# Deep interest network inference with gated attention over a behaviour sequence

A Trainium2 kernel in raw Bass, and a series of changes to it. Each change is traced through the code, then its result is given.

The kernel scores a batch of `B` samples, held as `TILES` tiles of 128, against `S` behaviour ids per sample. In each step the Pool queue gathers embedding rows into one half of `rows`, the tensor engine transposes and projects them in chunks of 8 tiles, and the scalar and vector engines form `featT`, `prodT` and the first-layer values. Two batch-normalised gates follow, each with statistics from `bn_stats`, a cross-partition matmul and a sigmoid; the resulting scores weight the rows, which are summed into `interest`. After the loop a three-layer network turns `interest` and the query into the output. In the loop the ordering between engines and DMA queues comes from hand-written semaphores, most of whose targets are computed from the step and chunk numbers.

## The inputs

The reference program's inputs, by name, type and shape:

~~~text
r_x: int32 [16384, 201]
L0_rec_emb: float32 [100001, 64]
L0_rec_au_W1: float32 [256, 32]
L0_rec_au_b1: float32 [32]
L0_rec_au_a1: float32 [1]
L0_rec_au_W2: float32 [32, 16]
L0_rec_au_b2: float32 [16]
L0_rec_au_a2: float32 [1]
L0_rec_au_W3: float32 [16, 1]
L0_rec_au_b3: float32 [1]
L0_rec_mlp_W1: float32 [128, 64]
L0_rec_mlp_b1: float32 [64]
L0_rec_mlp_W2: float32 [64, 32]
L0_rec_mlp_b2: float32 [32]
L0_rec_mlp_W3: float32 [32, 1]
L0_rec_mlp_b3: float32 [1]
~~~

## The kernel

This version passes the check below.

~~~python
from contextlib import ExitStack
import numpy as np
import concourse.bass as bass
from concourse import mybir
F32 = mybir.dt.float32
I32 = mybir.dt.int32
ALU = mybir.AluOpType
ACT = mybir.ActivationFunctionType
P = 128
EPS = 1e-9
COLS = 512
CHUNK_TILES = 8
LOOKAHEAD = 2
def din_kernel(nc, ids, emb, au_W1, au_b1, au_a1, au_W2, au_b2, au_a2, au_W3, au_b3,
               mlp_W1, mlp_b1, mlp_W2, mlp_b2, mlp_W3, mlp_b3, identity, same32, same16, out):
    V, D = emb.shape
    B = out.shape[0] * out.shape[1]
    S = ids.shape[0] - 1 - LOOKAHEAD
    TILES = B // P
    H1 = au_W1.shape[1]
    H2 = au_W2.shape[1]
    M1 = mlp_W1.shape[1]
    M2 = mlp_W2.shape[1]
    CHUNKS = TILES // CHUNK_TILES
    PAIRS = CHUNK_TILES // 2
    K1 = CHUNKS // 2
    K2 = K1 // 2
    N1 = K1 * COLS
    N2 = K2 * COLS
    WIDE = 2 * COLS
    RING = 3
    UNBIAS = float(B) / float(B - 1)
    assert 2 * D == P and 4 * H1 == P and 8 * H2 == P and S % 2 == 0
    with ExitStack() as ctx:
        def sb(name, shape, dt=F32):
            return ctx.enter_context(nc.sbuf_tensor(name, shape, dt))
        def ps(name, shape):
            return ctx.enter_context(nc.psum_tensor(name, shape, F32))
        def sem(name):
            return ctx.enter_context(nc.semaphore(name))
        masked_emb = nc.dram_tensor("masked_emb", (V, D), F32, kind="Internal").ap()
        rows = sb("rows", [P, 2, TILES, D])
        queryT = sb("queryT", [P, CHUNKS * COLS])
        query_part = sb("query_part", [P, N1])
        interest = sb("interest", [P, TILES, D])
        hidden = sb("hidden", [P, N1])
        gate1 = sb("gate1", [P, N1])
        z1 = hidden
        z2 = hidden[:, 0:N2]
        gate2 = hidden[:, N2:2 * N2]
        featT = sb("featT", [P, RING, COLS])
        prodT = sb("prodT", [P, RING, COLS])
        ids_raw = sb("ids_raw", [P, 2, TILES], I32)
        ids_ok = sb("ids_ok", [P, 2, TILES], I32)
        query_ids = sb("query_ids", [P, 2, TILES], I32)
        ident = sb("ident", [P, P])
        same1 = sb("same1", [P, P])
        same2 = sb("same2", [P, P])
        wparts = sb("wparts", [P, 4, 2 * H1])
        w_query = sb("w_query", [P, 2 * H1])
        w_row = sb("w_row", [P, 2 * H1])
        w_prod = wparts[:, 3, :]
        w2 = sb("w2", [P, 4 * H2])
        w3 = sb("w3", [P, 8])
        b1 = sb("b1", [P, 1])
        b2 = sb("b2", [P, 1])
        b3 = sb("b3", [P, 1])
        alphas = sb("alphas", [P, 2])
        one_minus = sb("one_minus", [P, 2])
        eps = sb("eps", [P, 1])
        zero_row = sb("zero_row", [1, D])
        stats1 = sb("stats1", [P, K1, 6])
        stats2 = sb("stats2", [P, K2, 6])
        moments = sb("moments", [P, 2, 2])
        offset = sb("offset", [P, 2])
        spread = sb("spread", [P, 2])
        std = sb("std", [P, 2])
        rstd = sb("rstd", [P, 2])
        shift = sb("shift", [P, 2])
        m_w1i = sb("m_w1i", [P, 2 * M1])
        m_w1q = sb("m_w1q", [P, 2 * M1])
        m_w2 = sb("m_w2", [P, 2 * M2])
        m_w3 = sb("m_w3", [2 * M2, 2])
        m_b1 = sb("m_b1", [P, 1])
        m_b2 = sb("m_b2", [2 * M2, 1])
        m_b3 = sb("m_b3", [P, 1])
        result = sb("result", [P, TILES])
        def mlp_h2(c):
            return (hidden if c < K1 else gate1)[0:2 * M2, (c % K1) * COLS:(c % K1 + 1) * COLS]
        turned = ps("turned", [P, 2, COLS])
        z1_ps = ps("z1_ps", [P, 2, COLS])
        z2_ps = ps("z2_ps", [P, 2, COLS])
        stat_ps = ps("stat_ps", [P, COLS])
        score_ps = ps("score_ps", [P, COLS])
        mean_ps = [stat_ps[:, 0:1], stat_ps[:, 2:3]]
        var_ps = [stat_ps[:, 1:2], stat_ps[:, 3:4]]
        consts_loaded = sem("consts_loaded")
        cleared = sem("cleared")
        zero_ready = sem("zero_ready")
        table_ready = sem("table_ready")
        weights_ready = sem("weights_ready")
        query_ids_loaded = sem("query_ids_loaded")
        query_ids_ready = sem("query_ids_ready")
        query_rows = sem("query_rows")
        query_turned = sem("query_turned")
        queryT_ready = sem("queryT_ready")
        query_projected = sem("query_projected")
        query_part_ready = sem("query_part_ready")
        z2_stats_seen = sem("z2_stats_seen")
        ids_loaded = [sem(f"ids_loaded{p}") for p in range(2)]
        ids_ready = sem("ids_ready")
        rows_free = sem("rows_free")
        gather_begun = sem("gather_begun")
        gathered = [[sem(f"gathered{p}_{c}") for c in range(CHUNKS)] for p in range(2)]
        chunk_turned = sem("chunk_turned")
        chunk_copied = sem("chunk_copied")
        chunk_times_query = sem("chunk_times_query")
        chunk_projected = sem("chunk_projected")
        z1_ready = sem("z1_ready")
        z1_stats = sem("z1_stats")
        moments_ready = [sem(f"moments_ready{n}") for n in (1, 2)]
        mean_ready = [sem(f"mean_ready{n}") for n in (1, 2)]
        offset_ready = [sem(f"offset_ready{n}") for n in (1, 2)]
        spread_ready = [sem(f"spread_ready{n}") for n in (1, 2)]
        var_ready = [sem(f"var_ready{n}") for n in (1, 2)]
        std_ready = [sem(f"std_ready{n}") for n in (1, 2)]
        rstd_ready = [sem(f"rstd_ready{n}") for n in (1, 2)]
        shift_ready = [sem(f"shift_ready{n}") for n in (1, 2)]
        sigmoid_done = [sem(f"sigmoid_done{n}") for n in (1, 2)]
        gate_ready = [sem(f"gate_ready{n}") for n in (1, 2)]
        h_ready = [sem(f"h_ready{n}") for n in (1, 2)]
        z2_projected = sem("z2_projected")
        z2_ready = sem("z2_ready")
        z2_stats = sem("z2_stats")
        scores_in_psum = sem("scores_in_psum")
        score_ready = sem("score_ready")
        weighted = sem("weighted")
        interest_cleared = sem("interest_cleared")
        interest_done = sem("interest_done")
        int_turned = sem("int_turned")
        int_copied = sem("int_copied")
        mlp1_done = sem("mlp1_done")
        mlp1_relu = sem("mlp1_relu")
        mlp2_done = sem("mlp2_done")
        mlp2_relu = sem("mlp2_relu")
        logits_done = sem("logits_done")
        result_ready = sem("result_ready")
        stored = sem("stored")
        block = ctx.enter_context(nc.Block())
        def column(v):
            return v.rearrange("(p a) -> p a", a=1)
        n_consts = 0
        @block.sync
        def _(sp):
            nonlocal n_consts
            def const(dst, src):
                nonlocal n_consts
                sp.dma_start(dst, src).then_inc(consts_loaded, 16)
                n_consts += 1
            sp.dma_start(query_ids[:, 0, :], ids[S]).then_inc(query_ids_loaded, 16)
            for s in range(2):
                sp.dma_start(ids_raw[:, s, :], ids[s]).then_inc(ids_loaded[s], 16)
            const(ident[:, :], identity)
            const(same1[:, :], same32)
            const(same2[:, :], same16)
            with nc.allow_non_contiguous_dma(reason="biases, one value in a partition"):
                for n in range(4):
                    const(b1[n * H1:(n + 1) * H1, :], column(au_b1))
                for n in range(8):
                    const(b2[n * H2:(n + 1) * H2, :], column(au_b2))
                const(b3[:, :], column(au_b3).to_broadcast([P, 1]))
                const(alphas[:, 0:1], column(au_a1).to_broadcast([P, 1]))
                const(alphas[:, 1:2], column(au_a2).to_broadcast([P, 1]))
                for par in range(2):
                    const(m_b1[par * M1:(par + 1) * M1, :], column(mlp_b1))
                    const(m_b2[par * M2:(par + 1) * M2, :], column(mlp_b2))
                const(m_b3[:, :], column(mlp_b3).to_broadcast([P, 1]))
                sp.wait_ge(cleared, 1)
                for par in range(2):
                    q = slice(par * D, (par + 1) * D)
                    const(wparts[q, :, par * H1:(par + 1) * H1], au_W1.rearrange("(k d) c -> d k c", d=D))
                    const(m_w1i[q, par * M1:(par + 1) * M1], mlp_W1[0:D, :])
                    const(m_w1q[q, par * M1:(par + 1) * M1], mlp_W1[D:2 * D, :])
                    const(m_w2[par * M1:(par + 1) * M1, par * M2:(par + 1) * M2], mlp_W2)
                    const(m_w3[par * M2:(par + 1) * M2, par:par + 1], mlp_W3)
                for n in range(4):
                    const(w2[n * H1:(n + 1) * H1, n * H2:(n + 1) * H2], au_W2)
                for n in range(8):
                    const(w3[n * H2:(n + 1) * H2, n:n + 1], au_W3)
            with sp.Fori(0, S // 2) as i:
                for par in range(2):
                    sp.wait_ge(ids_ready, 2 * i + par + 1)
                    sp.dma_start(ids_raw[:, par, :], ids[2 * i + par + LOOKAHEAD]).then_inc(ids_loaded[par], 16)
            sp.wait_ge(result_ready, 1)
            sp.dma_start(out, result[:, :]).then_inc(stored, 16)
            sp.wait_ge(stored, 16)
            for par in range(2):
                sp.wait_ge(ids_loaded[par], 16 * (S // 2 + 1))
        @block.gpsimd
        def _(pool):
            pool.wait_ge(query_ids_ready, 1)
            for t in range(TILES):
                pool.indirect_dma_start(interest[:, t, :], None, emb,
                                        bass.IndirectOffsetOnAxis(query_ids[:, 1, t:t + 1], 0)
                                        ).then_inc(query_rows, 16)
            pool.wait_ge(table_ready, 32)
            with nc.Fori(0, S // 2, engines=[mybir.EngineType.Pool], hint_back_edge=True) as i:
                for par in range(2):
                    pool.wait_ge(rows_free, 2 * i + par + 1)
                    pool.wait_ge(ids_ready, 2 * i + par + 1)
                    pool.sem_inc(gather_begun, 1)
                    for t in range(TILES):
                        pool.indirect_dma_start(rows[:, par, t, :], None, masked_emb,
                                                bass.IndirectOffsetOnAxis(ids_ok[:, par, t:t + 1], 0)
                                                ).then_inc(gathered[par][t // CHUNK_TILES], 16)
        @block.tensor
        def _(pe):
            pe.wait_ge(consts_loaded, 16 * n_consts)
            pe.wait_ge(query_rows, 16 * TILES)
            def turn(src, c):
                for r in range(PAIRS):
                    last = pe.transpose(turned[:, c % 2, r * P:(r + 1) * P],
                                        src[:, 2 * r:2 * r + 2, :].rearrange("p t d -> p (t d)"), ident[:, :])
                return last
            def chunk_rows(x, c):
                return x[:, CHUNK_TILES * c:CHUNK_TILES * (c + 1), :]
            def query_projection(c):
                pe.wait_ge(queryT_ready, c + 1)
                if c == 0:
                    pe.wait_ge(weights_ready, 2)
                if c % 2 == 0 and c >= 4:
                    pe.wait_ge(query_part_ready, c // 2 - 1)
                g = c % 2
                mm = pe.matmul(z1_ps[g * D:(g + 1) * D, (c // 2) % 2, :], w_query[:, :],
                               queryT[:, c * COLS:(c + 1) * COLS], start=True, stop=True)
                if g:
                    mm.then_inc(query_projected, 1)
            for c in range(CHUNKS):
                if c >= 2:
                    pe.wait_ge(queryT_ready, c - 1)
                turn(chunk_rows(interest, c), c).then_inc(query_turned, 1)
                if c >= 1:
                    query_projection(c - 1)
            query_projection(CHUNKS - 1)
            pe.wait_ge(query_part_ready, K1)
            def step(i, par):
                s = 2 * i + par
                def projection(c):
                    pe.wait_ge(chunk_copied, s * CHUNKS + c + 1)
                    g = c % 2
                    if g == 0 and c >= 4:
                        pe.wait_ge(z1_ready, s * K1 + c // 2 - 1)
                    z = z1_ps[g * D:(g + 1) * D, (c // 2) % 2, :]
                    pe.matmul(z, w_row[:, :], featT[:, c % RING, :], start=True, stop=False)
                    pe.wait_ge(chunk_times_query, s * CHUNKS + c + 1)
                    pe.matmul(z, w_prod, prodT[:, c % RING, :], start=False, stop=True
                              ).then_inc(chunk_projected, 1)
                for c in range(CHUNKS):
                    pe.wait_ge(gathered[par][c], (i + 1) * (16 * CHUNK_TILES))
                    if c >= 2:
                        pe.wait_ge(chunk_times_query, s * CHUNKS + c - 1)
                    turn(chunk_rows(rows[:, par, :, :], c), c).then_inc(chunk_turned, 1)
                    if c >= 1:
                        projection(c - 1)
                projection(CHUNKS - 1)
                def batch_statistics(n, same):
                    pe.wait_ge(moments_ready[n], s + 1)
                    pe.matmul(mean_ps[n], same, moments[:, n, 0:1], start=True, stop=True
                              ).then_inc(mean_ready[n], 1)
                    pe.wait_ge(spread_ready[n], s + 1)
                    pe.matmul(var_ps[n], same, spread[:, n:n + 1], start=True, stop=True
                              ).then_inc(var_ready[n], 1)
                batch_statistics(0, same1[:, :])
                for k in range(K1):
                    if k % 2 == 0 and k >= 4:
                        pe.wait_ge(z2_ready, s * K2 + k // 2 - 1)
                    pe.wait_ge(h_ready[0], s * K1 + k + 1)
                    half = k % 2
                    mm = pe.matmul(z2_ps[half * D:(half + 1) * D, (k // 2) % 2, :], w2[:, :],
                                   gate1[:, k * COLS:(k + 1) * COLS], start=True, stop=True)
                    if half:
                        mm.then_inc(z2_projected, 1)
                batch_statistics(1, same2[:, :])
                for n in range(N2 // P):
                    if n % PAIRS == 0:
                        pe.wait_ge(h_ready[1], s * K2 + n // PAIRS + 1)
                    j, r = n // PAIRS, n % PAIRS
                    dst = score_ps[:, 32 * j:32 * j + 32].rearrange("p (h r a) -> p r h a", r=PAIRS, a=2)[:, r]
                    mm = pe.matmul(dst, gate2[:, n * P:(n + 1) * P], w3[:, :], start=True, stop=True)
                mm.then_inc(scores_in_psum, 1)
            with pe.Fori(0, S // 2) as i:
                for par in range(2):
                    step(i, par)
            def mlp1(c):
                if c >= 2:
                    pe.wait_ge(mlp1_relu, c - 1)
                z = z1_ps[:, c % 2, :]
                pe.matmul(z, m_w1q[:, :], queryT[:, c * COLS:(c + 1) * COLS], start=True, stop=False)
                pe.wait_ge(int_copied, c + 1)
                pe.matmul(z, m_w1i[:, :], featT[:, c % RING, :], start=False, stop=True).then_inc(mlp1_done, 1)
            def mlp2(c):
                if c >= 1:
                    pe.wait_ge(mlp2_relu, c)
                pe.wait_ge(mlp1_relu, c + 1)
                pe.matmul(stat_ps[0:2 * M2, :], m_w2[:, :], prodT[:, c % RING, :],
                          start=True, stop=True).then_inc(mlp2_done, 1)
            def logits(c):
                pe.wait_ge(mlp2_relu, c + 1)
                for r in range(PAIRS):
                    t = CHUNK_TILES * c + 2 * r
                    last = pe.matmul(score_ps[:, t:t + 2], mlp_h2(c)[:, r * P:(r + 1) * P], m_w3[:, :],
                                     start=True, stop=True)
                return last
            for c in range(CHUNKS + 2):
                if c < CHUNKS:
                    if c >= 2:
                        pe.wait_ge(int_copied, c - 1)
                    pe.wait_ge(interest_done, (S - 1) * CHUNKS + c + 1)
                    turn(chunk_rows(interest, c), c).then_inc(int_turned, 1)
                if 0 <= c - 1 < CHUNKS:
                    mlp1(c - 1)
                if c >= 2:
                    mlp2(c - 2)
                if c == CHUNKS:
                    pe.wait_ge(weighted, S * CHUNKS)
                if c >= CHUNKS:
                    for n in range((c - CHUNKS) * (CHUNKS - 2), min((c - CHUNKS + 1) * (CHUNKS - 2), CHUNKS)):
                        mm = logits(n)
            mm.then_inc(logits_done, 1)
        @block.scalar
        def _(act):
            act.dma_start(masked_emb[1:V, :].rearrange("(a b) d -> a (b d)", a=32),
                          emb[1:V, :].rearrange("(a b) d -> a (b d)", a=32)).then_inc(table_ready, 16)
            act.wait_ge(zero_ready, 1)
            act.dma_start(masked_emb[0:1, :], zero_row[:, :]).then_inc(table_ready, 16)
            for c in range(CHUNKS):
                act.wait_ge(query_turned, c + 1)
                act.activation(queryT[:, c * COLS:(c + 1) * COLS], turned[:, c % 2, :], ACT.Copy
                               ).then_inc(queryT_ready, 1)
            def step(i, par):
                s = 2 * i + par
                for c in range(CHUNKS):
                    act.wait_ge(chunk_turned, s * CHUNKS + c + 1)
                    if c >= RING:
                        act.wait_ge(chunk_projected, s * CHUNKS + c - RING + 1)
                    act.activation(featT[:, c % RING, :], turned[:, c % 2, :], ACT.Copy
                                   ).then_inc(chunk_copied, 1)
                def gates(n, z, gate, width):
                    count = width // WIDE
                    act.wait_ge(var_ready[n], s + 1)
                    act.activation(std[:, n:n + 1], var_ps[n], ACT.Sqrt, bias=eps[:, :], scale=UNBIAS
                                   ).then_inc(std_ready[n], 1)
                    act.wait_ge(shift_ready[n], s + 1)
                    def sigmoid(w):
                        q = slice(w * WIDE, (w + 1) * WIDE)
                        act.activation(gate[:, q], z[:, q], ACT.Sigmoid, bias=shift[:, n:n + 1],
                                       scale=rstd[:, n:n + 1]).then_inc(sigmoid_done[n], 1)
                    sigmoid(0)
                    for k in range(width // COLS):
                        q = slice(k * COLS, (k + 1) * COLS)
                        if k % (WIDE // COLS) == 0:
                            w = k // (WIDE // COLS)
                            if w + 1 < count:
                                sigmoid(w + 1)
                            act.wait_ge(sigmoid_done[n], s * count + w + 1)
                        if k >= 2:
                            act.wait_ge(h_ready[n], s * (width // COLS) + k - 1)
                        act.activation(turned[:, k % 2, :], gate[:, q], ACT.Identity, bias=alphas[:, n:n + 1],
                                       scale=one_minus[:, n:n + 1]).then_inc(gate_ready[n], 1)
                gates(0, z1, gate1, N1)
                for j in range(K2):
                    act.wait_ge(z2_projected, s * K2 + j + 1)
                    act.activation(z2[:, j * COLS:(j + 1) * COLS], z2_ps[:, j % 2, :], ACT.Identity,
                                   bias=b2[:, :]).then_inc(z2_ready, 1)
                gates(1, z2, gate2, N2)
                act.wait_ge(scores_in_psum, s + 1)
                act.activation(score_ps[:, 0:TILES], score_ps[:, 0:TILES], ACT.Identity, bias=b3[:, :]
                               ).then_inc(score_ready, 1)
            with act.Fori(0, S // 2) as i:
                for par in range(2):
                    step(i, par)
            for c in range(CHUNKS + 2):
                if c < CHUNKS:
                    act.wait_ge(int_turned, c + 1)
                    if c >= RING:
                        act.wait_ge(mlp1_done, c - RING + 1)
                    act.activation(featT[:, c % RING, :], turned[:, c % 2, :], ACT.Copy
                                   ).then_inc(int_copied, 1)
                if c >= 2:
                    act.wait_ge(mlp2_done, c - 1)
                    act.activation(mlp_h2(c - 2), stat_ps[0:2 * M2, :], ACT.Relu, bias=m_b2[:, :]
                                   ).then_inc(mlp2_relu, 1)
                if 0 <= c - 1 < CHUNKS:
                    act.wait_ge(mlp1_done, c)
                    if c - 1 >= RING:
                        act.wait_ge(mlp2_done, c - RING)
                    act.activation(prodT[:, (c - 1) % RING, :], z1_ps[:, (c - 1) % 2, :], ACT.Relu,
                                   bias=m_b1[:, :]).then_inc(mlp1_relu, 1)
            act.wait_ge(logits_done, 1)
            act.activation(result[:, :], score_ps[:, 0:TILES], ACT.Sigmoid, bias=m_b3[:, :]
                           ).then_inc(result_ready, 1)
        @block.vector
        def _(dve):
            def clamp(dst, src):
                return dve.tensor_scalar(dst, src, 0, V - 1, ALU.max, ALU.min)
            dve.wait_ge(query_ids_loaded, 16)
            clamp(query_ids[:, 1, :], query_ids[:, 0, :]).then_inc(query_ids_ready, 1)
            dve.memset(zero_row[:, :], 0.0).then_inc(zero_ready, 1)
            dve.sem_inc(rows_free, 2)
            for w in (wparts, m_w1i, m_w1q, m_w2, m_w3, w2, w3):
                m = dve.memset(w[:], 0.0)
            m.then_inc(cleared, 1)
            dve.memset(eps[:, :], EPS)
            for s in range(2):
                dve.wait_ge(ids_loaded[s], 16)
                clamp(ids_ok[:, s, :], ids_raw[:, s, :]).then_inc(ids_ready, 1)
            dve.wait_ge(consts_loaded, 16 * n_consts)
            dve.tensor_tensor(w_query[:, :], wparts[:, 0, :], wparts[:, 2, :], ALU.add).then_inc(weights_ready, 1)
            dve.tensor_tensor(w_row[:, :], wparts[:, 1, :], wparts[:, 2, :], ALU.subtract).then_inc(weights_ready, 1)
            dve.tensor_scalar(one_minus[:, :], alphas[:, :], -1.0, 1.0, ALU.mult, ALU.add).then_inc(weights_ready, 1)
            for k in range(K1):
                dve.wait_ge(query_projected, k + 1)
                dve.tensor_scalar(query_part[:, k * COLS:(k + 1) * COLS], z1_ps[:, k % 2, :], b1[:, :], None,
                                  ALU.add).then_inc(query_part_ready, 1)
            dve.memset(interest[:], 0.0).then_inc(interest_cleared, 1)
            def step(i, par):
                s = 2 * i + par
                def bank(k):
                    q = slice(k * COLS, (k + 1) * COLS)
                    dve.wait_ge(chunk_projected, s * CHUNKS + 2 * k + 2)
                    if k == 0:
                        dve.wait_ge(query_part_ready, K1)
                    dve.tensor_tensor(z1[:, q], z1_ps[:, k % 2, :], query_part[:, q], ALU.add
                                      ).then_inc(z1_ready, 1)
                    if k >= 1:
                        bank_statistics(k - 1)
                def bank_statistics(k):
                    dve.wait_ge(z1_ready, s * K1 + k + 1)
                    dve.bn_stats(stats1[:, k, :], z1[:, k * COLS:(k + 1) * COLS]).then_inc(z1_stats, 1)
                for c in range(CHUNKS):
                    dve.wait_ge(chunk_copied, s * CHUNKS + c + 1)
                    if c >= RING:
                        dve.wait_ge(chunk_projected, s * CHUNKS + c - RING + 1)
                    dve.tensor_tensor(prodT[:, c % RING, :], turned[:, c % 2, :],
                                      queryT[:, c * COLS:(c + 1) * COLS], ALU.mult
                                      ).then_inc(chunk_times_query, 1)
                    if c >= 3 and c % 2 == 1:
                        bank((c - 3) // 2)
                bank(K1 - 1)
                bank_statistics(K1 - 1)
                def statistics(n, stats):
                    dve.bn_aggr(moments[:, n, :], stats[:].rearrange("p k x -> p (k x)")
                                ).then_inc(moments_ready[n], 1)
                    dve.wait_ge(mean_ready[n], s + 1)
                    dve.tensor_tensor(offset[:, n:n + 1], moments[:, n, 0:1], mean_ps[n], ALU.subtract
                                      ).then_inc(offset_ready[n], 1)
                    dve.wait_ge(offset_ready[n], s + 1)
                    dve.scalar_tensor_tensor(spread[:, n:n + 1], offset[:, n:n + 1], offset[:, n:n + 1],
                                             moments[:, n, 1:2], ALU.mult, ALU.add).then_inc(spread_ready[n], 1)
                    dve.wait_ge(std_ready[n], s + 1)
                    dve.reciprocal(rstd[:, n:n + 1], std[:, n:n + 1]).then_inc(rstd_ready[n], 1)
                    dve.wait_ge(rstd_ready[n], s + 1)
                    dve.scalar_tensor_tensor(shift[:, n:n + 1], mean_ps[n], -1.0, rstd[:, n:n + 1],
                                             ALU.mult, ALU.mult).then_inc(shift_ready[n], 1)
                def gated(n, z, gate, width):
                    for k in range(width // COLS):
                        q = slice(k * COLS, (k + 1) * COLS)
                        dve.wait_ge(gate_ready[n], s * (width // COLS) + k + 1)
                        dve.tensor_tensor(gate[:, q], turned[:, k % 2, :], z[:, q], ALU.mult
                                          ).then_inc(h_ready[n], 1)
                dve.wait_ge(ids_loaded[par], (i + 2) * 16)
                dve.wait_ge(z1_stats, s * K1 + K1)
                clamp(ids_ok[:, par, :], ids_raw[:, par, :]).then_inc(ids_ready, 1)
                statistics(0, stats1)
                gated(0, z1, gate1, N1)
                for j in range(K2):
                    dve.wait_ge(z2_ready, s * K2 + j + 1)
                    dve.bn_stats(stats2[:, j, :], z2[:, j * COLS:(j + 1) * COLS]).then_inc(z2_stats, 1)
                dve.wait_ge(z2_stats, s * K2 + K2)
                dve.sem_inc(z2_stats_seen, 1)
                statistics(1, stats2)
                gated(1, z2, gate2, N2)
                def add_chunk(c):
                    t = slice(c * CHUNK_TILES, (c + 1) * CHUNK_TILES)
                    if c == 0:
                        dve.wait_ge(interest_cleared, 1)
                    dve.wait_ge(weighted, s * CHUNKS + c + 1)
                    dve.tensor_tensor(interest[:, t, :], interest[:, t, :],
                                      z2_ps[:, c % 2, :].rearrange("p (t d) -> p t d", d=D), ALU.add
                                      ).then_inc(interest_done, 1)
                dve.wait_ge(score_ready, s + 1)
                for c in range(CHUNKS):
                    t = slice(c * CHUNK_TILES, (c + 1) * CHUNK_TILES)
                    if c >= 2:
                        dve.wait_ge(interest_done, s * CHUNKS + c - 1)
                    dve.tensor_tensor(z2_ps[:, c % 2, :].rearrange("p (t d) -> p t d", d=D),
                                      rows[:, par, t, :],
                                      score_ps[:, t].rearrange("p (t a) -> p t a", a=1
                                                               ).to_broadcast([P, CHUNK_TILES, D]),
                                      ALU.mult).then_inc(weighted, 1)
                    if c >= 1:
                        add_chunk(c - 1)
                add_chunk(CHUNKS - 1)
                dve.sem_inc(rows_free, 1)
            with dve.Fori(0, S // 2) as i:
                for par in range(2):
                    step(i, par)
def kernel(**inputs):
    from concourse import bacc
    from concourse.bass_utils import run_bass_kernel_spmd
    x = np.asarray(inputs["r_x"])
    batch, width = x.shape
    ids = np.zeros((width + LOOKAHEAD, P, batch // P), x.dtype)
    ids[:width] = x.T.reshape(width, P, batch // P)
    p = np.arange(P)
    arrays = {"ids": ids}
    for name in ("emb", "au_W1", "au_b1", "au_a1", "au_W2", "au_b2", "au_a2", "au_W3", "au_b3",
                 "mlp_W1", "mlp_b1", "mlp_W2", "mlp_b2", "mlp_W3", "mlp_b3"):
        arrays[name] = np.ascontiguousarray(inputs["L0_rec_" + name])
    h1, h2 = arrays["au_W2"].shape
    arrays["identity"] = np.eye(P, dtype=np.float32)
    arrays["same32"] = (p[:, None] % h1 == p[None, :] % h1).astype(np.float32) * np.float32(h1 / P)
    arrays["same16"] = (p[:, None] % h2 == p[None, :] % h2).astype(np.float32) * np.float32(h2 / P)
    nc = bacc.Bacc("TRN2", target_bir_lowering=False, num_devices=1)
    args = {n: nc.dram_tensor(n, a.shape, mybir.dt.from_np(a.dtype), kind="ExternalInput").ap()
            for n, a in arrays.items()}
    args["out"] = nc.dram_tensor("out", (P, batch // P), F32, kind="ExternalOutput").ap()
    din_kernel(nc, **args)
    got = run_bass_kernel_spmd(nc, [arrays], core_ids=[0])
    return got.results[0]["out"].reshape(batch)
~~~

## The check

Each version is built for the chip and then run in the instruction-level simulator with its race detector on. The run must end, and the outputs must be finite and agree with the reference within bounds. A version can fail by a data race (a PSUM bank conflict among them), a semaphore race, a deadlock, NaN or inf, wrong values, a read of memory that it has not written, or a refusal by the build. The simulator fills memory that was never written with NaN and refuses most reads of bytes that still belong to an earlier tile.

## Change 1, to the kernel above

~~~diff
--- before.py
+++ after.py
@@ -422,7 +422,7 @@
                 dve.wait_ge(query_projected, k + 1)
                 dve.tensor_scalar(query_part[:, k * COLS:(k + 1) * COLS], z1_ps[:, k % 2, :], b1[:, :], None,
                                   ALU.add).then_inc(query_part_ready, 1)
-            dve.memset(interest[:], 0.0).then_inc(interest_cleared, 1)
+            dve.memset(interest[:], 0.0).then_inc(rows_free, 2)
             def step(i, par):
                 s = 2 * i + par
                 def bank(k):
@@ -438,7 +438,7 @@
                     dve.wait_ge(z1_ready, s * K1 + k + 1)
                     dve.bn_stats(stats1[:, k, :], z1[:, k * COLS:(k + 1) * COLS]).then_inc(z1_stats, 1)
                 for c in range(CHUNKS):
-                    dve.wait_ge(chunk_copied, s * CHUNKS + c + 1)
+                    dve.wait_ge(chunk_turned, s * CHUNKS + c + 1)
                     if c >= RING:
                         dve.wait_ge(chunk_projected, s * CHUNKS + c - RING + 1)
                     dve.tensor_tensor(prodT[:, c % RING, :], turned[:, c % 2, :],
~~~

The change makes the memset of `interest` increment `rows_free` by 2 instead of `interest_cleared`, and lets the `prodT` product wait on `chunk_turned` instead of `chunk_copied`. Two things are to be checked: whether the gathers' wait on `rows_free` and `add_chunk`'s wait on `interest_cleared` each pass once the work they guard is done, and whether the `featT` copy and the `prodT` product access each `turned` bank at separate times.

`dve.sem_inc(rows_free, 2)` already raises `rows_free` to 2, and the memset of `interest` now makes it 4 before step 0. Pool's targets for `i = 1` are 3 and 4, so they no longer stand for finished steps. `interest_cleared` has no increment left, so `dve.wait_ge(interest_cleared, 1)` in `add_chunk(0)` cannot pass. Both faults act late in step 0: the early gathers still need `ids_ready` at 3, raised by the clamp after all chunks, and `add_chunk(0)` comes after the scores.

Chunk 0 of step 0 comes earlier. `turn` raises `chunk_turned` to 1, and both the scalar engine and the vector engine now wait for exactly that value. One then reads `turned[:, 0, :]` into `featT`, the other reads the same slice into `prodT`. The slice is 512 fp32, 2048 bytes: one whole bank over all 128 partitions. No line makes either wait for the other.

The Trainium skill's PSUM page counts two engines reading one bank and quadrant together as a collision, which returns wrong data. The two reads race.

Verdict: it fails with a data race.

Result: the version failed with a data race.

~~~text
PsumBankConflict: PSUM bank conflict (core 0): Activation READ(turned) and the earlier DVE READ(turned) both use PSUM bank 0, partitions 0-31, and nothing orders them: the earlier instruction is DVE instruction #25 and engine Activation is only synchronized with DVE instructions through #23. Two engines may not access one 2048-byte PSUM bank within the same 32-partition quadrant at the same time, reads included and whether or not their bytes overlap (here partitions 0-127 on DVE and 0-127 on Activation): the bank is one single-ported RAM per partition and the hardware does not arbitrate. On trn2 the NEFF runs to completion and NRT reports TRAINIUM_NC_ERROR_TYPE_PSUM_COLLISION (NRT_EXEC_COMPLETED_WITH_ERR, code 1004), a colliding read can return corrupted data and a colliding Activation or DVE write is mostly dropped; measured for every pairing of a PE write, an Activation read or write and a DVE read or write in one block, clean across quadrants and across banks. Order the two with a semaphore wait, or put them on different banks. (neuron-cc's scheduler fences such pairs, in a pass concourse does not run; Tile serializes the accesses to each PSUM bank.)
[cut]
~~~

## Change 2, to the kernel above

~~~diff
--- before.py
+++ after.py
@@ -10,6 +10,7 @@
 EPS = 1e-9
 COLS = 512
 CHUNK_TILES = 8
+SP_GROUP = 16
 LOOKAHEAD = 2
 def din_kernel(nc, ids, emb, au_W1, au_b1, au_a1, au_W2, au_b2, au_a2, au_W3, au_b3,
                mlp_W1, mlp_b1, mlp_W2, mlp_b2, mlp_W3, mlp_b3, identity, same32, same16, out):
@@ -29,6 +30,7 @@
     N2 = K2 * COLS
     WIDE = 2 * COLS
     RING = 3
+    SP_TILE = TILES - 1
     UNBIAS = float(B) / float(B - 1)
     assert 2 * D == P and 4 * H1 == P and 8 * H2 == P and S % 2 == 0
     with ExitStack() as ctx:
@@ -52,6 +54,7 @@
         prodT = sb("prodT", [P, RING, COLS])
         ids_raw = sb("ids_raw", [P, 2, TILES], I32)
         ids_ok = sb("ids_ok", [P, 2, TILES], I32)
+        sp_ids = sb("sp_ids", [1, 2, P], I32)
         query_ids = sb("query_ids", [P, 2, TILES], I32)
         ident = sb("ident", [P, P])
         same1 = sb("same1", [P, P])
@@ -112,6 +115,9 @@
         rows_free = sem("rows_free")
         gather_begun = sem("gather_begun")
         gathered = [[sem(f"gathered{p}_{c}") for c in range(CHUNKS)] for p in range(2)]
+        sp_ids_ready = [sem(f"sp_ids_ready{p}") for p in range(2)]
+        sp_begun = sem("sp_begun")
+        sp_gathered = [[sem(f"sp_gathered{p}_{g}") for g in range(P // SP_GROUP)] for p in range(2)]
         chunk_turned = sem("chunk_turned")
         chunk_copied = sem("chunk_copied")
         chunk_times_query = sem("chunk_times_query")
@@ -187,10 +193,26 @@
                     const(w2[n * H1:(n + 1) * H1, n * H2:(n + 1) * H2], au_W2)
                 for n in range(8):
                     const(w3[n * H2:(n + 1) * H2, n:n + 1], au_W3)
+            sp.wait_ge(table_ready, 32)
             with sp.Fori(0, S // 2) as i:
                 for par in range(2):
-                    sp.wait_ge(ids_ready, 2 * i + par + 1)
-                    sp.dma_start(ids_raw[:, par, :], ids[2 * i + par + LOOKAHEAD]).then_inc(ids_loaded[par], 16)
+                    s = 2 * i + par
+                    sp.wait_ge(ids_ready, s + 1)
+                    sp.dma_start(ids_raw[:, par, :], ids[s + LOOKAHEAD]).then_inc(ids_loaded[par], 16)
+                    with nc.allow_non_contiguous_dma(reason="one id in a partition"):
+                        sp.dma_start(sp_ids[:, par, :], ids_ok[:, par, SP_TILE:SP_TILE + 1]
+                                     ).then_inc(sp_ids_ready[par], 16)
+                    sp.wait_ge(rows_free, s + 1)
+                    sp.wait_ge(sp_ids_ready[par], 16 * i + 16)
+                    sp.sem_inc(sp_begun, 1)
+                    for g in range(P // SP_GROUP):
+                        _, row_ids = nc.values_load_multi_w_load_instructions(
+                            sp_ids[0:1, par, g * SP_GROUP:(g + 1) * SP_GROUP],
+                            engines=[mybir.EngineType.SP], min_val=0, max_val=V - 1)
+                        for n, row_id in enumerate(row_ids):
+                            lane = g * SP_GROUP + n
+                            sp.dma_start(rows[lane:lane + 1, par, SP_TILE, :],
+                                         masked_emb[bass.ds(row_id, 1), :]).then_inc(sp_gathered[par][g], 16)
             sp.wait_ge(result_ready, 1)
             sp.dma_start(out, result[:, :]).then_inc(stored, 16)
             sp.wait_ge(stored, 16)
@@ -209,7 +231,7 @@
                     pool.wait_ge(rows_free, 2 * i + par + 1)
                     pool.wait_ge(ids_ready, 2 * i + par + 1)
                     pool.sem_inc(gather_begun, 1)
-                    for t in range(TILES):
+                    for t in range(SP_TILE):
                         pool.indirect_dma_start(rows[:, par, t, :], None, masked_emb,
                                                 bass.IndirectOffsetOnAxis(ids_ok[:, par, t:t + 1], 0)
                                                 ).then_inc(gathered[par][t // CHUNK_TILES], 16)
@@ -256,7 +278,12 @@
                     pe.matmul(z, w_prod, prodT[:, c % RING, :], start=False, stop=True
                               ).then_inc(chunk_projected, 1)
                 for c in range(CHUNKS):
-                    pe.wait_ge(gathered[par][c], (i + 1) * (16 * CHUNK_TILES))
+                    if c < CHUNKS - 1:
+                        pe.wait_ge(gathered[par][c], (i + 1) * (16 * CHUNK_TILES))
+                    else:
+                        pe.wait_ge(gathered[par][c], (i + 1) * (16 * (CHUNK_TILES - 1)))
+                        for q in sp_gathered[par]:
+                            pe.wait_ge(q, (i + 1) * (16 * SP_GROUP))
                     if c >= 2:
                         pe.wait_ge(chunk_times_query, s * CHUNKS + c - 1)
                     turn(chunk_rows(rows[:, par, :, :], c), c).then_inc(chunk_turned, 1)
~~~

The change moves the gather of tile `SP_TILE` from the Pool queue to the SP queue, which reads each row id from `sp_ids` and issues one DMA per row. Two things are to be checked: whether `ids_ok` and `sp_ids` keep their values until the SP queue has read them, and whether the counts on `gathered` and `sp_gathered` cover every row of the last chunk before `turn` reads it.

In step `s` SP copies column `SP_TILE` of `ids_ok` into `sp_ids`, waits for `sp_ids_ready[par]` at `16 * i + 16`, loads the ids and issues 128 row DMAs that use them. The clamp of step `s` rewrites `ids_ok` only after the last `chunk_projected`, whose matmul follows the `turn` of the last chunk, and that `turn` waits for every `sp_gathered[par]`. Copy and loads are therefore over before the clamp. The next copy into that half of `sp_ids` waits for `ids_ready` at `s + 3`, which this clamp raises, so the loads precede it too.

Each `sp_gathered[par][g]` receives 16 DMAs of 16, 256 a round, equal to `16 * SP_GROUP`. Pool issues 7 gathers in the last chunk, 112 a round, equal to `16 * (CHUNK_TILES - 1)`. The following round on either queue needs `rows_free` at `s + 3`, raised when step `s` ends, so no later increment fills these sums. Each sum needs every DMA's full 16, which the Trainium skill's DMA page equates with landed data. Lanes 0 to 127 are each written once, and `sp.wait_ge(table_ready, 32)` covers both writes of `masked_emb`.

Verdict: it passes the check.

Result: the version passed the check.

## Change 3, to the kernel above

~~~diff
--- before.py
+++ after.py
@@ -272,9 +272,10 @@
                               ).then_inc(var_ready[n], 1)
                 batch_statistics(0, same1[:, :])
                 for k in range(K1):
-                    if k % 2 == 0 and k >= 4:
-                        pe.wait_ge(z2_ready, s * K2 + k // 2 - 1)
-                    pe.wait_ge(h_ready[0], s * K1 + k + 1)
+                    if k % 2 == 0:
+                        pe.wait_ge(h_ready[0], s * (N1 // WIDE) + k // 2 + 1)
+                        if k >= 4:
+                            pe.wait_ge(z2_ready, s * K2 + k // 2 - 1)
                     half = k % 2
                     mm = pe.matmul(z2_ps[half * D:(half + 1) * D, (k // 2) % 2, :], w2[:, :],
                                    gate1[:, k * COLS:(k + 1) * COLS], start=True, stop=True)
@@ -282,8 +283,8 @@
                         mm.then_inc(z2_projected, 1)
                 batch_statistics(1, same2[:, :])
                 for n in range(N2 // P):
-                    if n % PAIRS == 0:
-                        pe.wait_ge(h_ready[1], s * K2 + n // PAIRS + 1)
+                    if n % (WIDE // P) == 0:
+                        pe.wait_ge(h_ready[1], s * (N2 // WIDE) + n // (WIDE // P) + 1)
                     j, r = n // PAIRS, n % PAIRS
                     dst = score_ps[:, 32 * j:32 * j + 32].rearrange("p (h r a) -> p r h a", r=PAIRS, a=2)[:, r]
                     mm = pe.matmul(dst, gate2[:, n * P:(n + 1) * P], w3[:, :], start=True, stop=True)
~~~

The change makes the tensor engine wait on `h_ready` once per `WIDE` columns, with targets counted in `WIDE` blocks, before the `z2_ps` and `score_ps` matmuls. Two things are to be checked: whether each new `h_ready[0]` target implies that `gated` has written all the `gate1` columns read next, and whether each new `h_ready[1]` target implies the same for `gate2`.

`gated(0, z1, gate1, N1)` loops over `width // COLS` blocks and raises `h_ready[0]` once per 512 columns, `K1` times a step. The tensor engine now waits only at even `k`, for `s * (N1 // WIDE) + k // 2 + 1`. In step 0 at `k = 0` the target is 1, which one multiply satisfies: columns 0 to 511 of `gate1`. At `k = 1` there is no wait, yet the matmul reads `gate1[:, k * COLS:(k + 1) * COLS]`, columns 512 to 1023. The vector engine writes those in its second multiply, which raises `h_ready[0]` to 2. Nothing printed makes the matmul wait for it. The multiply replaces the sigmoid in place, so a chip could feed the bare sigmoid to `w2`.

`h_ready[1]` has the same fault: it rises once per 512 columns, while target 1 at `n = 0` admits eight matmuls reading 1024 columns of `gate2`. In step 1 the first `h_ready[0]` target, `K1 // 2 + 1`, is already met by step 0's `K1` increments. Both come later; the unordered read of `gate1` at `k = 1` of step 0 is met first.

Verdict: it fails with a data race.

Result: the version failed with a data race.

~~~text
RaceCondition: Single-core race (core 0)
READ(gate1) without proper synchronization with prior op WRITE(gate1) which is DVE instruction #64, but this READ is only synchronized with DVE instructions through #63.
Prior Instruction I-2953 : DVE TensorTensor wait:S[gate_ready1]>=R[DVE_tmp_2854] out=[dt.float32@gate1_set+512:[[4096, 128], [1, 512]]] in=[dt.float32@turned_set+512:[[1024, 128], [1, 512]], dt.float32@hidden_set+512:[[4096, 128], [1, 512]]] op=AluOpType.mult  update:S[h_ready1]++1
Current Instruction I-1666 :  PE Matmult out=[dt.float32@z2_ps_set+65536:[[1024, 64], [1, 512]]] in=[dt.float32@gate1_set+512:[[4096, 128], [1, 512]], dt.float32@w2_set:[[64, 128], [1, 64]]] start_tensor_calc=True stop_tensor_calc=True tile_size=(128, 64) tile_position=(0, 64)  update:S[z2_projected]++1
~~~
